# Triple-buffered score operands, with per-parity load semaphores and a reordered sync-engine DMA queue, in a fused cross-attention and MoE kernel

A Trainium2 kernel in raw Bass, reviewed for correctness before it was run.

## The reference

~~~python
import numpy as np
import jax
import jax.numpy as jnp
def _softmax(x, axis=-1):
    return jax.nn.softmax(x, axis=axis)
def _gelu(x):
    return jax.nn.gelu(x, approximate=True)
def _silu(x):
    return jax.nn.silu(x)
def _sigmoid(x):
    return jax.nn.sigmoid(x)
def _layernorm(x, axis=-1, eps=1e-05):
    m = jnp.mean(x, axis=axis, keepdims=True)
    v = jnp.var(x, axis=axis, keepdims=True)
    return (x - m) / jnp.sqrt(v + eps)
def _scatter_add(tgt, idx, src, axis=0):
    return tgt.at[idx].add(src)
def _segment_sum(src, seg, n):
    return jax.ops.segment_sum(src, seg, n)
kernel_name = 'mk_xattn_ffn_d1_seqx_r8_ce7f29'
def setup_inputs(seed: int=0):
    np.random.seed(seed)
    _w = jnp.asarray
    def _rec_inputs():
        import jax
        import jax.numpy as jnp
        _rk = jax.random.key(seed)
        x = 7.22e-05 + 1 * jax.random.normal(jax.random.fold_in(_rk, 1), (8, 256, 128), jnp.float32)
        _lenS = 256 - jax.random.randint(jax.random.fold_in(_rk, 7), (8,), 0, max(1, 256 // 4) + 1, jnp.int32)
        _lenS2 = 256 - jax.random.randint(jax.random.fold_in(_rk, 8), (8,), 0, max(1, 256 // 4) + 1, jnp.int32)
        _ctx_1024P = jax.random.normal(jax.random.fold_in(_rk, 11), (8, 16, 128), jnp.float32)
        _ctx_1024c = jax.random.dirichlet(jax.random.fold_in(_rk, 511), 0.3 * jnp.ones((16,), jnp.float32), (8, 256))
        _ctx_1024t = jnp.einsum('bsk,bkd->bsd', _ctx_1024c, _ctx_1024P)
        _ctx_1024t = _ctx_1024t * jax.lax.rsqrt(jnp.mean(jnp.square(_ctx_1024t)) + 1e-12) * 0.953939
        ctx_1024 = 4.13588e-05 + 0.999923 * (_ctx_1024t + 0.3 * jax.random.normal(jax.random.fold_in(_rk, 611), (8, 256, 128), jnp.float32))
        return (x, ctx_1024)
    x, ctx_1024 = _rec_inputs()
    def _L0_xattn_setup():
        import jax, jax.numpy as jnp
        import numpy as np
        EMBED = 128
        HEADS = 16
        HEAD_DIM = EMBED // HEADS
        key = jax.random.key(seed)
        ks = jax.random.split(key, 11)
        B, S, E = (4, 256, EMBED)
        scale = 1.0 / np.sqrt(E)
        inp = {'Q': jax.random.normal(ks[0], (B, S, E), jnp.float32), 'K': jax.random.normal(ks[1], (B, S, E), jnp.float32), 'V': jax.random.normal(ks[2], (B, S, E), jnp.float32), 'Wq': jax.random.normal(ks[3], (E, E), jnp.float32) * scale, 'Wk': jax.random.normal(ks[4], (E, E), jnp.float32) * scale, 'Wv': jax.random.normal(ks[5], (E, E), jnp.float32) * scale, 'Wo': jax.random.normal(ks[6], (E, E), jnp.float32) * scale, 'bq': jax.random.normal(ks[7], (E,), jnp.float32) * 0.01, 'bk': jax.random.normal(ks[8], (E,), jnp.float32) * 0.01, 'bv': jax.random.normal(ks[9], (E,), jnp.float32) * 0.01, 'bo': jax.random.normal(ks[10], (E,), jnp.float32) * 0.01}
        return inp
    _L0_xattn_all = _L0_xattn_setup()
    _L0_xattn_in = {k: v for k, v in _L0_xattn_all.items() if k in ('Wq', 'Wk', 'Wv', 'Wo', 'bq', 'bk', 'bv', 'bo')}
    del _L0_xattn_all
    def _L0_ffn_setup():
        import jax, jax.numpy as jnp
        import numpy as np
        H_DIM, E_DIM = (128, 64)
        N_SHARED, N_ROUTED, TOP_K = (2, 16, 4)
        B, S = (4, 256)
        key = jax.random.key(seed)
        ks = jax.random.split(key, 6)
        sc = 1.0 / np.sqrt(H_DIM)
        ec = 1.0 / np.sqrt(E_DIM)
        return {'x': jax.random.normal(ks[0], (B, S, H_DIM), dtype=jnp.float32), 'shared_up': jax.random.uniform(ks[1], (N_SHARED, E_DIM, H_DIM), jnp.float32, -sc, sc), 'shared_down': jax.random.uniform(ks[2], (N_SHARED, H_DIM, E_DIM), jnp.float32, -ec, ec), 'routed_up': jax.random.uniform(ks[3], (N_ROUTED, E_DIM, H_DIM), jnp.float32, -sc, sc), 'routed_down': jax.random.uniform(ks[4], (N_ROUTED, H_DIM, E_DIM), jnp.float32, -ec, ec), 'router_w': jax.random.uniform(ks[5], (N_ROUTED, H_DIM), jnp.float32, -sc, sc)}
    _L0_ffn_all = _L0_ffn_setup()
    _L0_ffn_in = {k: v for k, v in _L0_ffn_all.items() if k in ('shared_up', 'shared_down', 'routed_up', 'routed_down', 'router_w')}
    del _L0_ffn_all
    return {'x': x, 'ctx_1024': ctx_1024, 'L0_xattn_Wq': _L0_xattn_in['Wq'], 'L0_xattn_Wk': _L0_xattn_in['Wk'], 'L0_xattn_Wv': _L0_xattn_in['Wv'], 'L0_xattn_Wo': _L0_xattn_in['Wo'], 'L0_xattn_bq': _L0_xattn_in['bq'], 'L0_xattn_bk': _L0_xattn_in['bk'], 'L0_xattn_bv': _L0_xattn_in['bv'], 'L0_xattn_bo': _L0_xattn_in['bo'], 'L0_ffn_shared_up': _L0_ffn_in['shared_up'], 'L0_ffn_shared_down': _L0_ffn_in['shared_down'], 'L0_ffn_routed_up': _L0_ffn_in['routed_up'], 'L0_ffn_routed_down': _L0_ffn_in['routed_down'], 'L0_ffn_router_w': _L0_ffn_in['router_w']}
def reference(x, ctx_1024, L0_xattn_Wq, L0_xattn_Wk, L0_xattn_Wv, L0_xattn_Wo, L0_xattn_bq, L0_xattn_bk, L0_xattn_bv, L0_xattn_bo, L0_ffn_shared_up, L0_ffn_shared_down, L0_ffn_routed_up, L0_ffn_routed_down, L0_ffn_router_w):
    import jax
    import jax.numpy as jnp
    def _L0_xattn_ref(Q, K, V, Wq, Wk, Wv, Wo, bq, bk, bv, bo):
        import jax, jax.numpy as jnp
        import numpy as np
        EMBED = 128
        HEADS = 16
        HEAD_DIM = EMBED // HEADS
        B, S, E = Q.shape
        H, Dh = (HEADS, HEAD_DIM)
        q = (Q @ Wq.T + bq).reshape(B, S, H, Dh).transpose(0, 2, 1, 3)
        k = (K @ Wk.T + bk).reshape(B, S, H, Dh).transpose(0, 2, 1, 3)
        v = (V @ Wv.T + bv).reshape(B, S, H, Dh).transpose(0, 2, 1, 3)
        A = jnp.einsum('bhqd,bhkd->bhqk', q, k) / np.sqrt(Dh).astype(np.float32)
        causal = jnp.tril(jnp.ones((S, S), dtype=bool))
        A = jnp.where(causal, A, -jnp.inf)
        w = jax.nn.softmax(A, axis=-1)
        out = jnp.einsum('bhqk,bhkd->bhqd', w, v)
        out = out.transpose(0, 2, 1, 3).reshape(B, S, E)
        return out @ Wo.T + bo
    def _L0_ffn_ref(x, shared_up, shared_down, routed_up, routed_down, router_w):
        import jax, jax.numpy as jnp
        import numpy as np
        H_DIM, E_DIM = (128, 64)
        N_SHARED, N_ROUTED, TOP_K = (2, 16, 4)
        B, S = (4, 256)
        b, s, h = x.shape
        xt = x.reshape(-1, h)
        up_s = jnp.einsum('th,seh->tse', xt, shared_up)
        shared = jnp.einsum('tse,she->th', jax.nn.gelu(up_s, approximate=False), shared_down)
        probs = jax.nn.softmax(xt @ router_w.T, axis=-1)
        topk_p, topk_i = jax.lax.top_k(probs, TOP_K)
        gate = jnp.zeros_like(probs).at[jnp.arange(xt.shape[0])[:, None], topk_i].add(topk_p)
        up_r = jnp.einsum('th,reh->tre', xt, routed_up)
        act = jax.nn.gelu(up_r, approximate=False) * gate[:, :, None]
        routed = jnp.einsum('tre,rhe->th', act, routed_down)
        return (shared + routed).reshape(b, s, h)
    x = x + _L0_xattn_ref(_layernorm(x, axis=-1), ctx_1024, ctx_1024, L0_xattn_Wq, L0_xattn_Wk, L0_xattn_Wv, L0_xattn_Wo, L0_xattn_bq, L0_xattn_bk, L0_xattn_bv, L0_xattn_bo)
    x = x + _L0_ffn_ref(_layernorm(x, axis=-1), L0_ffn_shared_up, L0_ffn_shared_down, L0_ffn_routed_up, L0_ffn_routed_down, L0_ffn_router_w)
    return x
_drawn_inputs = setup_inputs
def setup_inputs(seed=0):
    import zlib
    import numpy as np
    out = dict(_drawn_inputs(seed))
    spreads = {}
    factors = {'L0_xattn_bq': 23.384, 'L0_xattn_bk': 64.0, 'L0_xattn_bv': 5.672, 'L0_xattn_bo': 5.415}
    for name, (base, spread) in spreads.items():
        noise = np.random.default_rng([zlib.crc32(name.encode()), seed]).standard_normal(out[name].shape)
        drawn = base * np.exp(spread * noise) if base else spread * noise
        out[name] = jnp.asarray(drawn.astype(out[name].dtype))
    for name, factor in factors.items():
        out[name] = (out[name] * factor).astype(out[name].dtype)
    return out
~~~

## The kernel before

This version passed the check below.

Parts that the change does not touch are left out, as marked.

~~~python
from contextlib import ExitStack
import numpy as np
import concourse.bass as bass
from concourse import mybir
F32 = mybir.dt.float32
F32R = mybir.dt.float32r
BF16 = mybir.dt.bfloat16
U32 = mybir.dt.uint32
ALU = mybir.AluOpType
ACT = mybir.ActivationFunctionType
AX = mybir.AxisListType.X
P = 128
BANK = 512
class Turn:
    def __init__(self, at, first, batches):
        self.at, self.first, self.batches = at, first, batches
    def batch(self, lag):
        c = self.at - lag
        return None if isinstance(c, int) and not 0 <= c < self.batches else c
    def side(self, lag):
        return (self.first - lag) % 2
def count(n):
    return max(n, 0) if isinstance(n, int) else n
def xattn_moe_kernel(nc, x, ctx_t, wq_t, wk_t, wv_t, wo_t, bq, bk, bv, bo, sup_t, rup_t, sdown, rdown, router_t,
                     ident, ident_bf, future, spread, expert_no, head_rows, out):
    NB, S, E = x.shape
    T = NB * S
    H, DH = 16, 8
    QB = S // P
    G, J = 4, 4
    UNITS = 12
    NR, TOPK = router_t.shape[1], 4
    NCH = (sup_t.shape[1] + rup_t.shape[1]) // P
    NTT = T // P
    NCT = T // BANK
    PAIRS = ((0, 3), (0, 4), (0, 5), (1, 3), (1, 4), (2, 3))
    MROWS, MROW0 = 2, 96
    VW = 32
    VSTEP = VW // DH
    LAST_LAG = 4
    X_PARTS = ((0, 2), (2, 4), (4, 8), (8, 12), (12, 16))
    QK_TICK = 1
    x_v = x.rearrange("b (t p) e -> p (b t) e", p=P)
    out_v = out.rearrange("b (t p) e -> p (b t) e", p=P)
    with ExitStack() as stack:
        def sb(name, shape, dt):
            return stack.enter_context(nc.sbuf_tensor("sb_" + name, shape, dt))
        def sem(name):
            return stack.enter_context(nc.semaphore("s_" + name))
        psum = stack.enter_context(nc.psum_tensor("psum", [P, 8, BANK], F32))
        BANK_M, MB, BANK_S, SB, BANK_PV, BANK_A, BANK_B = 0, 3, 3, 2, 5, 6, 7
# ... lines 52 to 73 left out
        first_exp = sb("first_exp", [P, 1], F32)
        ones_b = sb("ones_b", [MROWS * H, S], BF16)
        x2 = sb("x2", [P, NTT, E], F32)
        xn = sb("xn", [P, NTT, E], F32)
        xn_t = sb("xn_t", [E, T], F32)
        st1 = sb("st1", [P, NTT, 6], F32)
        mv1 = sb("mv1", [P, NTT, 2], F32)
        var1 = sb("var1", [P, NTT], F32)
        rs1 = sb("rs1", [P, NTT], F32)
        halfs = sb("halfs", [P, NTT], F32)
        ctx2 = [sb(f"ctx{s}", [E, S], F32) for s in range(2)]
        qk2 = [sb(f"qk{s}", [P, 6, S], BF16) for s in range(2)]
        qk_res = sb("qk_res", [P, 2, S], F32)
        qk_op = [sb(f"qk_op{s}", [P, H, 2, S], BF16) for s in range(2)]
        q_op, k_op = [o[:, :, 0, :] for o in qk_op], [o[:, :, 1, :] for o in qk_op]
        v_op = [sb(f"v_op{s}", [P, QB, H, VW], F32) for s in range(2)]
        mx = [sb(f"mx{s}", [P, QB, H], F32) for s in range(2)]
        m_parts = [sb(f"m_parts{h}", [P, QB, P // 8, H // 2], BF16) for h in range(2)]
        m_t = [sb(f"m_t{h}", [MROWS * H // 2, S], BF16) for h in range(2)]
        probs = [sb(f"probs{g}", [P, J * S + J * P], F32) for g in range(G)]
        up_f, dn_f = probs[2][:, 0:NCH * P], probs[3][:, 0:NCH * E]
        o_raw = sb("o_raw", [P, G, S], F32)
        num = sb("num", [P, S], F32)
        den = sb("den", [P, H * S // P], F32)
        rden = sb("rden", [P, H * S // P], F32)
        rden_h = sb("rden_h", [P, S], F32)
# ... lines 100 to 120 left out
        UP_BANKS, NF = 3, 4
        DOWN_LAG = 3
        gel = [probs[2 * (n // 3)][:, BANK * (n % 3):BANK * (n % 3) + BANK] for n in range(NF + 1)]
        hid = [probs[2 * (n // 3) + 1][:, BANK * (n % 3):BANK * (n % 3) + BANK] for n in range(NF + 1)]
        buf = [k % NF for k in range(NCH - 1)] + [NF]
        hid_h = [sb(f"hid_h{n}", [P, BANK], F32R) for n in range(NF + 1)]
        hid_l = [sb(f"hid_l{n}", [P, BANK], F32R) for n in range(NF + 1)]
        y_t = o_raw[:, 0:2, :].rearrange("p g q -> p (g q)")
        y = o_raw[:, 2:4, :].rearrange("p g (a e) -> p (g a) e", e=E)
        x_in = [sem(f"x_in{q}") for q in range(len(X_PARTS))]
        id_in, w_in, c_in, ff_in = sem("id_in"), sem("w_in"), sem("c_in"), sem("ff_in")
        zero_set, half_set, ones_set, ones_in, v_ones_set = (sem("zero_set"), sem("half_set"), sem("ones_set"),
                                                             sem("ones_in"), sem("v_ones_set"))
        zeros_set = [sem(f"zeros_set{s}") for s in range(2)]
        stats1, rstd1, xn_done, xnt_ps, xnt_read = sem("stats1"), sem("rstd1"), sem("xn_done"), sem("xnt_ps"), sem("xnt_read")
        resid = sem("resid")
        bv_spread, bv_ps, bo_done = sem("bv_spread"), sem("bv_ps"), sem("bo_done")
        pads_set = sem("pads_set")
        w_hi, w_lo, spr_set = sem("w_hi"), sem("w_lo"), sem("spr_set")
        ctx_in, ctx1_in = sem("ctx_in"), sem("ctx1_in")
        qk_ps, qk_hi, qk_less = sem("qk_ps"), sem("qk_hi"), sem("qk_less")
        qk_mid, qk_lo = sem("qk_mid"), sem("qk_lo")
        op_in = [sem(f"op_in{h}") for h in range(2)]
        v_ps, v_read = sem("v_ps"), sem("v_read")
        m_ps, m_max = sem("m_ps"), sem("m_max")
        m_split, mt_ps, mt_read = sem("m_split"), sem("mt_ps"), sem("mt_read")
        m_in = [sem(f"m_in{h}") for h in range(2)]
        s_ps, s_exp, s_mask = sem("s_ps"), sem("s_exp"), sem("s_mask")
        pv_ps, pv_read = sem("pv_ps"), sem("pv_read")
        num_in, den_in, rden_in = sem("num_in"), sem("den_in"), sem("rden_in")
        den_inv, rden_ps, att_done, o_ps, x2_done = sem("den_inv"), sem("rden_ps"), sem("att_done"), sem("o_ps"), sem("x2_done")
        stats2, rstd2, xn2_done = sem("stats2"), sem("rstd2"), sem("xn2_done")
        xn2t_ps, xn2t_read, xh_done, xl_done = sem("xn2t_ps"), sem("xn2t_read"), sem("xh_done"), sem("xl_done")
        r_ps, r_exp, r_step = sem("r_ps"), sem("r_exp"), sem("r_step")
        g_step, g_last = sem("g_step"), sem("g_last")
# ... lines 156 to 160 left out
        RSTEPS = 11
# ... lines 162 to 167 left out
        def early_chunk(turn, t):
            m = early.get((turn.at, t)) if isinstance(turn.at, int) else None
            return None if m is None else divmod(m, NCH)
        def last_scores(turn):
            return isinstance(turn.at, int) and turn.at == NB + 1
        def exp_units(turn, t):
            return [n for n in (2 * t, 2 * t + 1) if n < UNITS] if last_scores(turn) else [t]
        def sums(turn, t):
            c2, c3 = turn.batch(2), turn.batch(3)
            if last_scores(turn):
                steps = {1: [(c3, 3)], 3: [(c2, 0)], 4: [(c2, 1)], 6: [(c2, 2)], 7: [(c2, 3)]}
            elif isinstance(turn.at, int) and turn.at > NB + 1:
                steps = {}
            else:
                steps = {1: [(c3, 3)], 5: [(c2, 0)], 8: [(c2, 1)], 11: [(c2, 2)]}
            return [(c, g) for c, g in steps.get(t, []) if c is not None]
        def sums_read(turn, t):
# ... lines 185 to 189 left out
            else:
                steps = {1: [(c3, 1)], 9: [(c2, 0)]}
            return [(c, n) for c, n in steps.get(t, []) if c is not None]
        def projection(turn, t, unit):
            if isinstance(turn.at, int) and turn.at < 2:
                return {(0, unit): Turn(0, 0, NB), (0, UNITS - 1): Turn(1, 1, NB)}.get((turn.at, t))
            return turn if t == unit and turn.batch(0) is not None else None
        xn_units = {(0, 9): 1, (1, 4): 2, (1, 7): 3, (1, 10): 4}
        users = {
            BANK_A: [("qk", 0, qk_less, 2, 2), ("router", 4, r_step, RSTEPS, 5), ("v", 1, v_read, 1, 1), ("gates", 4, gt_read, 1, 2)],
            BANK_B: [("max1", 2, mt_read, 2, 2), ("xn2", 4, xh_done, 1, 1), ("max0", 1, mt_read, 2, 1), ("rden", 3, att_done, 1, 1),
                     ("o", 3, x2_done, 1, 1)],
        }
        def bank_free(turn, bank, step):
            order = users[bank]
            at = [u[0] for u in order].index(step)
            for back in range(1, 3 * len(order)):
                name, lag, reader, per, which = order[(at - back) % len(order)]
                c = Turn(turn.at - (0 if back <= at else 1 + (back - at - 1) // len(order)), 0, NB).batch(lag)
                if c is not None:
                    return reader, count(per * c + which)
            return None
        @block.sync
        def _(sp):
            def load_x(q):
                tiles = slice(*X_PARTS[q])
                sp.dma_start(x2[:, tiles, :], x_v[:, tiles, :]).then_inc(x_in[q], 16)
            def load_ctx(c, side, done):
                start = c * S
                sp.dma_start(ctx2[side][:, :], ctx_t[:, bass.ds(start, S)]).then_inc(done, 16)
            load_x(0)
            sp.dma_start(id_f[:, :], ident).then_inc(id_in, 16)
            for dst, src in ((wq_sb, wq_t), (wk_sb, wk_t), (bq_sb, bq), (bk_sb, bk)):
                sp.dma_start(dst[:, :], src).then_inc(w_in, 16)
            def operands(c, side, half):
                heads = slice(half * H // 2, (half + 1) * H // 2)
                rows = slice(half * P // 2, (half + 1) * P // 2)
                if isinstance(c, int) and c < 2:
                    sp.wait_ge(zeros_set[side], 2)
                sp.wait_ge(qk_lo, count(c + 1))
                if isinstance(c, int) and c == 1:
                    sp.wait_ge(m_ps, UNITS // 2 * half + 1)
                sp.wait_ge(s_ps, count(UNITS * (c - 2) + UNITS // 2 * (half + 1)))
                qk = qk2[side]
                for n, (a, b) in enumerate(PAIRS):
                    sp.dma_start(qk_op[side][DH * n:DH * n + DH, heads, :, :], qk[rows, a:b + 1:b - a, :]).then_inc(op_in[half], 16)
            def maxima(c, side, half):
                heads = slice(half * H // 2, (half + 1) * H // 2)
                sp.wait_ge(mt_read, count(2 * c + 1 + half))
                sp.dma_start(q_op[side][MROW0:MROW0 + MROWS, heads, :], m_t[half][:, :]).then_inc(m_in[half], 16)
            def turn_of(turn):
                c = turn.batch(0)
                if c is not None and not (isinstance(c, int) and c < 2):
                    sp.wait_ge(v_ps, count(c - 1))
                    load_ctx(c, turn.side(0), ctx_in)
                if isinstance(c, int) and c == 0:
                    load_ctx(0, 0, ctx_in)
                    load_x(1)
                    load_ctx(1, 1, ctx1_in)
                    sp.wait_ge(pads_set, 1)
                    for dst, src in ((id_b, ident_bf), (fut, future), (wv_sb, wv_t), (bv_sb, bv), (wo_sb, wo_t),
                                     (rw_sb, router_t), (hrow[0:H, :], head_rows), (exno, expert_no.partition_broadcast(P)),
                                     (bo_sb, bo.partition_broadcast(P))):
                        sp.dma_start(dst[:, :], src).then_inc(c_in, 16)
                    for q in range(2, len(X_PARTS)):
                        load_x(q)
                    for dst, src in ((up_f[:, 0:P], sup_t), (up_f[:, P:NCH * P], rup_t), (dn_f[:, 0:E], sdown),
                                     (dn_f[:, E:NCH * E].rearrange("p (c h) -> p c h", h=E), rdown), (spr_b[:, :, :], spread)):
                        sp.dma_start(dst, src).then_inc(ff_in, 16)
                c = turn.batch(1)
                if c is not None:
                    operands(c, turn.side(1), 1)
                c = turn.batch(2)
                if c is not None:
                    maxima(c, turn.side(2), 1)
                c = turn.batch(3)
                if c is not None:
                    sp.wait_ge(pv_read, count(2 * c + 2))
                    sp.wait_ge(den_inv, count(c))
                    sp.dma_start(den[:, :], o_raw[1:P:VW, :, :]).then_inc(den_in, 16)
                    sp.wait_ge(att_done, count(c))
                    sp.dma_start(num[:, :], o_raw[0:P:VSTEP, :, :]).then_inc(num_in, 16)
                c = turn.batch(3)
                if c is not None:
                    sp.wait_ge(den_inv, count(c + 1))
                    sp.wait_ge(rden_ps, count(c))
                    sp.dma_start(rden_h[0:H, :], rden[:, :]).then_inc(rden_in, 16)
                c = turn.batch(0)
                if c is not None:
                    operands(c, turn.side(0), 0)
                c = turn.batch(1)
                if c is not None:
                    maxima(c, turn.side(1), 0)
            attention(turn_of)
            with sp.Fori(0, NCT) as n:
                sp.wait_ge(y_done, n + 2)
                sp.dma_start(out_v[:, bass.ds(n * (BANK // P), BANK // P), :], y).then_inc(out_done, 16)
            sp.wait_ge(out_done, 16 * (NCT + 1))
        @block.gpsimd
        def _(pool):
            nc.gpsimd.memset(zero[:, :], 0.0).then_inc(zero_set, 1)
            nc.gpsimd.memset(halfs[:, :], -0.5).then_inc(half_set, 1)
            nc.gpsimd.memset(ones_b[:, :], 1.0).then_inc(ones_set, 1)
            def rstd_1(q):
                tiles = slice(*X_PARTS[q])
                pool.wait_ge(stats1, 2 * tiles.stop)
                nc.gpsimd.tensor_scalar(var1[:, tiles], mv1[:, tiles, 1], 1e-5, None, ALU.add).then_inc(rstd1, 1)
                pool.wait_ge(rstd1, 2 * q + 1)
                nc.gpsimd.tensor_tensor(rs1[:, tiles], var1[:, tiles], halfs[:, tiles], ALU.pow).then_inc(rstd1, 1)
            def lo_part(dst, full, high, n=slice(None)):
                return nc.gpsimd.tensor_tensor(dst[:, n], full[:, n], high[:, n].bitcast(F32), ALU.subtract)
            def select(c, t):
                g, u = divmod(t, 3)
                pool.wait_ge(s_exp, count(UNITS * c + t + 1))
                if u < 2:
                    v = probs[g][:, u * BANK:(u + 1) * BANK].rearrange("p (j q) -> p j q", j=2)[:, :, 0:P]
                else:
                    v = probs[g][:, J * S:J * S + J * P].rearrange("p (j q) -> p j q", j=J)
                nc.gpsimd.affine_select(out=v, in_=v, compare_op=ALU.is_ge, fill=0.0, base=0,
                                        pattern=[[0, v.shape[1]], [1, P]], channel_multiplier=-1).then_inc(s_mask, 1)
            def add_bo(q):
                tiles = slice(4 * q, 4 * q + 4)
                pool.wait_ge(xn_done, 4 * q + 4)
                pool.wait_ge(bo_done, 1)
                nc.gpsimd.tensor_tensor(x2[:, tiles, :], x2[:, tiles, :],
                                        bo_sb[:, :].unsqueeze(1).to_broadcast([P, 4, E]), ALU.add).then_inc(resid, 1)
            def project(turn):
                c = turn.batch(0)
                qk = qk2[turn.side(0)]
                pool.wait_ge(qk_mid, count(c + 1))
                nc.gpsimd.tensor_tensor(qk[:, 2:6:3, :], qk_res[:, :, :], qk[:, 1:5:3, :], ALU.subtract).then_inc(qk_lo, 1)
            def turn_of(turn):
                for t in range(UNITS):
                    c = turn.batch(4)
                    if t == 0 and c is not None:
                        pool.wait_ge(stats2, count(4 * c + 4))
                        nc.gpsimd.tensor_scalar(var2[:, :], mv2[:, :, 1], 1e-5, None, ALU.add).then_inc(rstd2, 1)
                        pool.wait_ge(rstd2, count(2 * c + 1))
                        nc.gpsimd.tensor_tensor(rs2[:, :], var2[:, :], halfs[:, 0:QB], ALU.pow).then_inc(rstd2, 1)
                    if t == 10 and c is not None:
                        pool.wait_ge(r_step, count(RSTEPS * (c + 1)))
                        nc.gpsimd.tensor_copy(g_parts[:, :, 0, :], gate[:, :, :]).then_inc(g_step, 1)
                        pool.wait_ge(g_step, count(c + 1))
                        nc.gpsimd.tensor_tensor(g_parts[:, :, 1, :], gate[:, :, :], g_parts[:, :, 0, :].bitcast(F32), ALU.subtract)\
                            .then_inc(g_last, 1)
                    c = turn.batch(2)
                    if c is not None:
                        for n in exp_units(turn, t):
                            select(c, n)
                    if isinstance(turn.at, int) and turn.at == 2 and t % 3 == 2:
                        add_bo(t // 3)
                    if isinstance(turn.at, int) and (turn.at, t) == (0, 9):
                        for q in range(2, len(X_PARTS)):
                            rstd_1(q)
                    p = projection(turn, t, QK_TICK + 1)
                    if p is not None:
                        project(p)
                    c = turn.batch(4)
                    if t == 6 and c is not None:
                        pool.wait_ge(xh_done, count(c + 1))
                        nc.gpsimd.tensor_tensor(xl[:, bass.ds(c * S, S)], xn2_t[:, :],
                                                xh[:, bass.ds(c * S, S)].bitcast(F32), ALU.subtract).then_inc(xl_done, 1)
                if not isinstance(turn.at, int):
                    return
                if turn.at == 0:
                    pool.wait_ge(ones_set, 1)
                    for side in range(2):
                        pool.wait_ge(zeros_set[side], 2)
                        pool.dma_start(k_op[side][MROW0:MROW0 + MROWS, :, :], ones_b[:, :]).then_inc(ones_in, 16)
                    pool.wait_ge(w_hi, 1)
                    lo_part(up_l, up_f, up_h).then_inc(w_lo, 1)
                if turn.at == 1:
                    pool.wait_ge(w_hi, 2)
                    lo_part(dn_l, dn_f, dn_h).then_inc(w_lo, 1)
            nc.gpsimd.memset(hrow[:, :], 0.0)
            nc.gpsimd.memset(rden_h[:, :], 0.0)
            for half in range(2):
                nc.gpsimd.memset(m_parts[half][:, :, :, :].rearrange("p a m h -> p (a m h)").bitcast(F32), 0.0)
            nc.gpsimd.memset(g_parts[:, :, :, :].rearrange("p a n r -> p (a n r)").bitcast(F32), 0.0)
            nc.gpsimd.memset(spr[:, :].bitcast(F32), 0.0).then_inc(pads_set, 1)
            pool.wait_ge(half_set, 1)
            nc.gpsimd.memset(qk_op[0][:, 0:H // 2, :, :].bitcast(F32), 0.0).then_inc(zeros_set[0], 1)
            rstd_1(0)
            nc.gpsimd.memset(qk_op[0][:, H // 2:H, :, :].bitcast(F32), 0.0).then_inc(zeros_set[0], 1)
            rstd_1(1)
            attention(turn_of)
        @block.scalar
        def _(act):
            act.sem_inc(gt_read, 1)
            def zeros_1(half):
                nc.scalar.copy(qk_op[1][:, half * H // 2:(half + 1) * H // 2, :, :].rearrange("p h n s -> p (h n s)"),
                               zero[:, :].to_broadcast([P, H * S])).then_inc(zeros_set[1], 1)
            act.wait_ge(zero_set, 1)
            nc.scalar.activation(first_exp[:, :], zero[:, :], ACT.Exp).then_inc(unused, 1)
# ... lines 384 to 394 left out
            def read_d(n):
                act.wait_ge(d_ps, (n + 1) * NCH)
                act.wait_ge(y_ps, n + 1)
                nc.scalar.copy(y_t, psum[:, 5, :]).then_inc(d_read, 1)
            def chunk(n, k, first):
                gelu(n, k)
                if k > 0:
                    high(n, k - 1)
                elif not first:
                    high(n - 1, NCH - 1)
                if k == DOWN_LAG - 1 and not first:
                    read_d(n - 1)
            def read_xn(q):
# ... lines 408 to 412 left out
                act.wait_ge(num_in, count(16 * c))
                act.wait_ge(den_in, count(16 * c))
                nc.scalar.copy(o_raw[:, 2 * n:2 * n + 2, :].rearrange("p g q -> p (g q)"), psum[:, BANK_PV, :])\
                    .then_inc(pv_read, 1)
            def read_maxima(c, half):
                act.wait_ge(mt_ps, count(2 * c + 1 + half))
                act.wait_ge(m_in[half], count(16 * c))
                nc.scalar.copy(m_t[half][:, :], psum[0:MROWS * H // 2, BANK_B, 0:S // 2].bitcast(BF16)).then_inc(mt_read, 1)
            def project(turn):
                c = turn.batch(0)
                act.wait_ge(qk_ps, count(c + 1))
                for half in range(2):
                    act.wait_ge(op_in[half], count(96 * (c - 1)))
                if isinstance(c, int) and c == 0:
                    act.wait_ge(w_in, 64)
                for n, bias in enumerate((bq_sb, bk_sb)):
                    nc.scalar.activation(qk2[turn.side(0)][:, 3 * n, :], psum[:, BANK_A, S * n:S * n + S], ACT.Identity,
                                         bias=bias[:, :]).then_inc(qk_hi, 1)
            def turn_of(turn):
                for t in range(UNITS):
                    c = turn.batch(2)
                    for n in exp_units(turn, t) if c is not None else []:
                        g, u = divmod(n, 3)
                        act.wait_ge(s_ps, count(UNITS * c + n + 1))
                        nc.scalar.activation(probs[g][:, u * BANK:(u + 1) * BANK], psum[:, BANK_S + n % SB, :], ACT.Exp,
                                             scale=float(DH) ** -0.5).then_inc(s_exp, 1)
                    if t == 0 and c is not None:
                        read_maxima(c, 1)
                    for c, n in sums_read(turn, t):
                        read_pv(c, n)
                    if isinstance(turn.at, int) and (turn.at, t) == (0, 9):
                        zeros_1(1)
                    p = projection(turn, t, QK_TICK)
# ... lines 446 to 500 left out
        def _(dve):
# ... lines 502 to 517 left out
            def finish(n):
                dve.wait_ge(y_ps, n + 2)
                dve.wait_ge(out_done, 16 * (n + 1))
                nc.vector.tensor_tensor(y, psum[:, BANK_B, :].rearrange("p (a e) -> p a e", e=E),
                                        x2[:, bass.ds(n * (BANK // P), BANK // P), :], ALU.add).then_inc(y_done, 1)
            def chunk(n, k, first):
                gated(n, k)
                if k > 0:
# ... lines 526 to 544 left out
            def split_maxima(c, side, half):
                heads = slice(half * H // 2, (half + 1) * H // 2)
                m = mx[side][:, :, heads]
                high, low = (m_parts[half][:, :, n, :] for n in range(2))
                dve.wait_ge(m_max, count(UNITS * c + UNITS // 2 * (half + 1)))
                dve.wait_ge(mt_ps, count(2 * c - 1 + half))
                nc.vector.tensor_scalar(high, m, -1.0, None, ALU.mult).then_inc(m_split, 1)
# ... lines 552 to 583 left out
            def project(turn):
                c = turn.batch(0)
                qk = qk2[turn.side(0)]
                dve.wait_ge(qk_lo, count(c))
                dve.wait_ge(qk_hi, count(2 * c + 2))
                for n, bias in enumerate((bq_sb, bk_sb)):
                    nc.vector.scalar_tensor_tensor(qk_res[:, n, :], psum[:, BANK_A, S * n:S * n + S], bias[:, :],
                                                   qk[:, 3 * n, :], ALU.add, ALU.subtract).then_inc(qk_less, 1)
                dve.wait_ge(qk_less, count(2 * c + 2))
                nc.vector.tensor_copy(qk[:, 1:5:3, :], qk_res[:, :, :]).then_inc(qk_mid, 1)
            def turn_of(turn):
                for t in range(UNITS):
                    c = turn.batch(1)
                    if c is not None:
                        g, u = divmod(t, 3)
                        dve.wait_ge(m_ps, count(UNITS * c + t + 1))
                        if u < 2:
                            src = psum[:, BANK_M + t % MB, :].rearrange("p (j k) -> p j k", j=2)
# ... lines 602 to 674 left out
        def _(pe):
# ... lines 676 to 680 left out
            def up(n, k):
# ... lines 682 to 688 left out
                if k > 0:
                    pe.wait_ge(hid_done, count(at - 1) if isinstance(at, int) else at - 1)
                    mm(psum[:, 3 + k % 2, :], spr[:, P * (k - 1):P * k], gate_t[:, cols], start=True, stop=True).then_inc(gate_ps, 1)
            def down(n, k):
# ... lines 693 to 701 left out
            def transpose_y(n):
# ... lines 703 to 706 left out
                last.then_inc(y_ps, 1)
            def chunk(n, k, first):
                up(n, k)
                if k >= DOWN_LAG:
                    down(n, k - DOWN_LAG)
                elif not first:
                    down(n - 1, NCH - DOWN_LAG + k)
                if k == DOWN_LAG and not first:
                    transpose_y(n - 1)
            def transpose_xn(q):
                a, b = X_PARTS[q]
                pe.wait_ge(xn_done, b)
                if q >= 2:
                    pe.wait_ge(xnt_read, q - 1)
                for n in range(b - a):
                    last = nc.tensor.transpose(psum[:, BANK_PV - q % 2, P * n:P * n + P], xn[:, a + n, :], id_f[:, :])
                last.then_inc(xnt_ps, 1)
            def max_unit(c, side, t):
                g, u = divmod(t, 3)
                if t % 6 == 0:
                    pe.wait_ge(op_in[t // 6], count(96 * (c + 1)))
                pe.wait_ge(m_max, count(UNITS * c + t - MB + 1))
                bank = psum[:, BANK_M + t % MB, :]
                if u < 2:
                    heads = [J * g + 2 * u, J * g + 2 * u + 1]
                    v = bank.rearrange("p (j k) -> p j k", j=2)
                    mm(v[:, :, P:2 * P], id_b[:, :], fut[:, :].unsqueeze(1).to_broadcast([P, 2, P]), start=True, stop=False,
                       skip_group_check=True)
                    for n, h in enumerate(heads):
                        last = mm(v[:, n, :], q_op[side][0:MROW0, h, P:2 * P], k_op[side][0:MROW0, h, :], start=False,
                                  stop=(n == 1), skip_group_check=True)
                else:
                    v = bank.rearrange("p (j k) -> p j k", j=J)
                    mm(v, id_b[:, :], fut[:, :].unsqueeze(1).to_broadcast([P, J, P]), start=True, stop=False,
                       skip_group_check=True)
                    for n in range(J):
                        last = mm(v[:, n, :], q_op[side][0:MROW0, J * g + n, 0:P], k_op[side][0:MROW0, J * g + n, 0:P],
                                  start=False, stop=(n == J - 1), skip_group_check=True)
                last.then_inc(m_ps, 1)
            def exp_unit(c, side, t):
                g, u = divmod(t, 3)
                if t % 6 == 0:
                    pe.wait_ge(m_in[t // 6], count(16 * (c + 1)))
                pe.wait_ge(s_exp, count(UNITS * c + t - SB + 1))
                bank = psum[:, BANK_S + t % SB, :]
                if u < 2:
                    for n in range(2):
                        h = J * g + 2 * u + n
                        last = mm(bank[:, S * n:S * n + S], k_op[side][:, h, 0:P], q_op[side][:, h, :], start=True, stop=True)
                else:
                    for n in range(J):
                        h = J * g + n
                        last = mm(bank[:, P * n:P * n + P], k_op[side][:, h, P:2 * P], q_op[side][:, h, P:2 * P],
                                  start=True, stop=True)
                last.then_inc(s_ps, 1)
            def pv(c, side, g):
                pe.wait_ge(s_mask, count(UNITS * c + 3 * g + 3))
                if g == 0:
                    pe.wait_ge(v_read, count(c + 1))
# ... lines 766 to 784 left out
            def project(turn):
                c = turn.batch(0)
                if isinstance(c, int) and c < 2:
                    pe.wait_ge((ctx_in, ctx1_in)[c], 16)
                else:
                    pe.wait_ge(ctx_in, 16 * c)
                wait_bank(turn, BANK_A, "qk")
                mm(psum[:, BANK_A, S:2 * S], wk_sb[:, :], ctx2[turn.side(0)][:, :], start=True, stop=True)
                if isinstance(c, int) and c == 0:
                    transpose_xn(0)
                if isinstance(c, int):
                    pe.wait_ge(xnt_read, c + 1 if c < 2 else c // 2 + 2)
                mm(psum[:, BANK_A, 0:S], wq_sb[:, :], xn_t[:, bass.ds(c * S, S)], start=True, stop=True).then_inc(qk_ps, 1)
            def turn_of(turn):
                for t in range(UNITS):
                    c = turn.batch(1)
                    if c is not None:
                        max_unit(c, turn.side(1), t)
                    c = turn.batch(2)
                    if c is not None:
                        for n in exp_units(turn, t):
                            exp_unit(c, turn.side(2), n)
                        if t == 0:
                            transpose_maxima(turn, c, 1)
                    for c, g in sums(turn, t):
                        pv(c, turn.side(3 if g == 3 and not (last_scores(turn) and t > 1) else 2), g)
                    p = projection(turn, t, QK_TICK)
                    if p is not None:
                        project(p)
                    c = turn.batch(4)
                    if t == 3 and c is not None:
                        pe.wait_ge(xn2_done, count(QB * (c + 1)))
                        wait_bank(turn, BANK_B, "xn2")
                        for a in range(QB):
# ... lines 819 to 849 left out
                    if t == 11 and c is not None:
# ... lines 851 to 855 left out
                        last.then_inc(gt_ps, 1)
                    if isinstance(turn.at, int) and (turn.at, t) in xn_units:
                        transpose_xn(xn_units[turn.at, t])
                    at = early_chunk(turn, t)
                    if at == (0, 0):
# ... lines 861 to 864 left out
                        pe.wait_ge(gt_read, BANK // S + 1)
                        pe.wait_ge(m_max, UNITS * NB)
                        pe.wait_ge(s_exp, UNITS * NB)
                    if at == (0, 1):
                        pe.wait_ge(pv_read, 2 * NB)
# ... lines 870 to 872 left out
                        pe.wait_ge(xl_done, 2 * BANK // S)
                        pe.wait_ge(gt_read, 2 * BANK // S + 1)
                    if at is not None:
                        chunk(*at, at[0] == 0)
                if not isinstance(turn.at, int):
                    return
                if turn.at == 0:
                    pe.wait_ge(c_in, 16 * 9)
                    pe.wait_ge(bv_spread, 1)
                    mm(psum[:, BANK_B, 0:E], bv_all[:, :], wo_sb[:, :], start=True, stop=True).then_inc(bv_ps, 1)
                    pe.wait_ge(bo_done, 1)
                if turn.at == 1:
                    pe.wait_ge(ones_in, 32)
                    pe.wait_ge(xnt_read, len(X_PARTS))
            pe.sem_inc(y_ps, 1)
            pe.sem_inc(y_done, 1)
            pe.sem_inc(out_done, 16)
            pe.wait_ge(id_in, 16)
            pe.wait_ge(w_in, 64)
            attention(turn_of)
            pe.wait_ge(xh_done, NB)
            for k in range(len(early) - NCH, NCH):
                chunk(1, k, False)
            pe.wait_ge(xl_done, NB)
            pe.wait_ge(gt_read, NB + 1)
# ... lines 898 to 903 left out
def kernel(x, ctx_1024, L0_xattn_Wq, L0_xattn_Wk, L0_xattn_Wv, L0_xattn_Wo, L0_xattn_bq, L0_xattn_bk, L0_xattn_bv,
# ... lines 905 to 908 left out
    nb, s, e = x.shape
    heads, dh = 16, 8
    n = np.arange(e).reshape(2, heads // 2, dh).transpose(0, 2, 1).reshape(-1)
    r = np.arange(e).reshape(4, 4, dh).transpose(1, 2, 0).reshape(-1)
    n_routed, ed, _ = L0_ffn_routed_up.shape
# ... lines 914 to 916 left out
    for c in range(pairs):
        for half in range(2):
            spread[:, 2 * c + half, c, ed * half:ed * half + ed] = 1.0
    head_rows = np.zeros((heads, 4, dh, 4), np.float32)
    for h in range(heads):
        head_rows[h, h // 4, :, h % 4] = 1.0
    future = np.where(np.arange(128)[None, :] > np.arange(128)[:, None], -1e30, 0.0)
# ... lines 924 to 948 left out
    for name, a in arrays.items():
        a = np.ascontiguousarray(a)
        given[f"in_{name}"] = a
        args.append(nc.dram_tensor(f"in_{name}", a.shape, mybir.dt.from_np(a.dtype), kind="ExternalInput").ap())
    args.append(nc.dram_tensor("out_0", (nb, s, e), mybir.dt.float32, kind="ExternalOutput").ap())
# ... lines 954 to 957 left out
~~~

## The change

The packed query/key operands `qk_op` go from two buffers to three, so the loads for a batch no longer wait for the score units of the batch two ahead. Batch `c` uses buffer `c % 3`. Load completion is counted on `op_in[side][half]`, one pair per batch parity, and both halves are now issued in the batch's own turn. GpSimd zeroes the third buffer and writes its rows of ones during start-up.

~~~diff
--- before.py
+++ after.py
@@ -18,8 +18,10 @@
         c = self.at - lag
         return None if isinstance(c, int) and not 0 <= c < self.batches else c
     def side(self, lag):
         return (self.first - lag) % 2
+    def ops(self, lag):
+        return (self.first - lag) % 3
 def count(n):
     return max(n, 0) if isinstance(n, int) else n
 def xattn_moe_kernel(nc, x, ctx_t, wq_t, wk_t, wv_t, wo_t, bq, bk, bv, bo, sup_t, rup_t, sdown, rdown, router_t,
                      ident, ident_bf, future, spread, expert_no, head_rows, out):
@@ -83,9 +85,9 @@
         halfs = sb("halfs", [P, NTT], F32)
         ctx2 = [sb(f"ctx{s}", [E, S], F32) for s in range(2)]
         qk2 = [sb(f"qk{s}", [P, 6, S], BF16) for s in range(2)]
         qk_res = sb("qk_res", [P, 2, S], F32)
-        qk_op = [sb(f"qk_op{s}", [P, H, 2, S], BF16) for s in range(2)]
+        qk_op = [sb(f"qk_op{s}", [P, H, 2, S], BF16) for s in range(3)]
         q_op, k_op = [o[:, :, 0, :] for o in qk_op], [o[:, :, 1, :] for o in qk_op]
         v_op = [sb(f"v_op{s}", [P, QB, H, VW], F32) for s in range(2)]
         mx = [sb(f"mx{s}", [P, QB, H], F32) for s in range(2)]
         m_parts = [sb(f"m_parts{h}", [P, QB, P // 8, H // 2], BF16) for h in range(2)]
@@ -130,18 +132,18 @@
         x_in = [sem(f"x_in{q}") for q in range(len(X_PARTS))]
         id_in, w_in, c_in, ff_in = sem("id_in"), sem("w_in"), sem("c_in"), sem("ff_in")
         zero_set, half_set, ones_set, ones_in, v_ones_set = (sem("zero_set"), sem("half_set"), sem("ones_set"),
                                                              sem("ones_in"), sem("v_ones_set"))
-        zeros_set = [sem(f"zeros_set{s}") for s in range(2)]
+        zeros_set = [sem(f"zeros_set{s}") for s in range(3)]
         stats1, rstd1, xn_done, xnt_ps, xnt_read = sem("stats1"), sem("rstd1"), sem("xn_done"), sem("xnt_ps"), sem("xnt_read")
         resid = sem("resid")
         bv_spread, bv_ps, bo_done = sem("bv_spread"), sem("bv_ps"), sem("bo_done")
         pads_set = sem("pads_set")
         w_hi, w_lo, spr_set = sem("w_hi"), sem("w_lo"), sem("spr_set")
         ctx_in, ctx1_in = sem("ctx_in"), sem("ctx1_in")
         qk_ps, qk_hi, qk_less = sem("qk_ps"), sem("qk_hi"), sem("qk_less")
         qk_mid, qk_lo = sem("qk_mid"), sem("qk_lo")
-        op_in = [sem(f"op_in{h}") for h in range(2)]
+        op_in = [[sem(f"op_in{s}{h}") for h in range(2)] for s in range(2)]
         v_ps, v_read = sem("v_ps"), sem("v_read")
         m_ps, m_max = sem("m_ps"), sem("m_max")
         m_split, mt_ps, mt_read = sem("m_split"), sem("mt_ps"), sem("mt_read")
         m_in = [sem(f"m_in{h}") for h in range(2)]
@@ -223,21 +225,20 @@
                 sp.dma_start(dst[:, :], src).then_inc(w_in, 16)
             def operands(c, side, half):
                 heads = slice(half * H // 2, (half + 1) * H // 2)
                 rows = slice(half * P // 2, (half + 1) * P // 2)
-                if isinstance(c, int) and c < 2:
-                    sp.wait_ge(zeros_set[side], 2)
-                sp.wait_ge(qk_lo, count(c + 1))
-                if isinstance(c, int) and c == 1:
-                    sp.wait_ge(m_ps, UNITS // 2 * half + 1)
-                sp.wait_ge(s_ps, count(UNITS * (c - 2) + UNITS // 2 * (half + 1)))
+                if c < 3:
+                    sp.wait_ge(zeros_set[c], 2)
+                sp.wait_ge(qk_lo, c + 1)
+                sp.wait_ge(s_ps, count(UNITS * (c - 2)))
+                sp.wait_ge(m_ps, count(UNITS * (c - 1)))
                 qk = qk2[side]
                 for n, (a, b) in enumerate(PAIRS):
-                    sp.dma_start(qk_op[side][DH * n:DH * n + DH, heads, :, :], qk[rows, a:b + 1:b - a, :]).then_inc(op_in[half], 16)
-            def maxima(c, side, half):
+                    sp.dma_start(qk_op[c % 3][DH * n:DH * n + DH, heads, :, :], qk[rows, a:b + 1:b - a, :]).then_inc(op_in[side][half], 16)
+            def maxima(c, half):
                 heads = slice(half * H // 2, (half + 1) * H // 2)
                 sp.wait_ge(mt_read, count(2 * c + 1 + half))
-                sp.dma_start(q_op[side][MROW0:MROW0 + MROWS, heads, :], m_t[half][:, :]).then_inc(m_in[half], 16)
+                sp.dma_start(q_op[c % 3][MROW0:MROW0 + MROWS, heads, :], m_t[half][:, :]).then_inc(m_in[half], 16)
             def turn_of(turn):
                 c = turn.batch(0)
                 if c is not None and not (isinstance(c, int) and c < 2):
                     sp.wait_ge(v_ps, count(c - 1))
@@ -255,32 +256,30 @@
                         load_x(q)
                     for dst, src in ((up_f[:, 0:P], sup_t), (up_f[:, P:NCH * P], rup_t), (dn_f[:, 0:E], sdown),
                                      (dn_f[:, E:NCH * E].rearrange("p (c h) -> p c h", h=E), rdown), (spr_b[:, :, :], spread)):
                         sp.dma_start(dst, src).then_inc(ff_in, 16)
-                c = turn.batch(1)
-                if c is not None:
-                    operands(c, turn.side(1), 1)
                 c = turn.batch(2)
                 if c is not None:
-                    maxima(c, turn.side(2), 1)
+                    maxima(c, 1)
                 c = turn.batch(3)
                 if c is not None:
                     sp.wait_ge(pv_read, count(2 * c + 2))
                     sp.wait_ge(den_inv, count(c))
                     sp.dma_start(den[:, :], o_raw[1:P:VW, :, :]).then_inc(den_in, 16)
                     sp.wait_ge(att_done, count(c))
                     sp.dma_start(num[:, :], o_raw[0:P:VSTEP, :, :]).then_inc(num_in, 16)
-                c = turn.batch(3)
-                if c is not None:
                     sp.wait_ge(den_inv, count(c + 1))
                     sp.wait_ge(rden_ps, count(c))
                     sp.dma_start(rden_h[0:H, :], rden[:, :]).then_inc(rden_in, 16)
                 c = turn.batch(0)
                 if c is not None:
                     operands(c, turn.side(0), 0)
                 c = turn.batch(1)
                 if c is not None:
-                    maxima(c, turn.side(1), 0)
+                    maxima(c, 0)
+                c = turn.batch(0)
+                if c is not None:
+                    operands(c, turn.side(0), 1)
             attention(turn_of)
             with sp.Fori(0, NCT) as n:
                 sp.wait_ge(y_done, n + 2)
                 sp.dma_start(out_v[:, bass.ds(n * (BANK // P), BANK // P), :], y).then_inc(out_done, 16)
@@ -351,10 +350,13 @@
                                                 xh[:, bass.ds(c * S, S)].bitcast(F32), ALU.subtract).then_inc(xl_done, 1)
                 if not isinstance(turn.at, int):
                     return
                 if turn.at == 0:
+                    for half in range(2):
+                        nc.gpsimd.memset(qk_op[2][:, half * H // 2:(half + 1) * H // 2, :, :].bitcast(F32), 0.0)\
+                            .then_inc(zeros_set[2], 1)
                     pool.wait_ge(ones_set, 1)
-                    for side in range(2):
+                    for side in range(3):
                         pool.wait_ge(zeros_set[side], 2)
                         pool.dma_start(k_op[side][MROW0:MROW0 + MROWS, :, :], ones_b[:, :]).then_inc(ones_in, 16)
                     pool.wait_ge(w_hi, 1)
                     lo_part(up_l, up_f, up_h).then_inc(w_lo, 1)
@@ -421,9 +423,9 @@
             def project(turn):
                 c = turn.batch(0)
                 act.wait_ge(qk_ps, count(c + 1))
                 for half in range(2):
-                    act.wait_ge(op_in[half], count(96 * (c - 1)))
+                    act.wait_ge(op_in[turn.side(0)][half], 96 * (c // 2))
                 if isinstance(c, int) and c == 0:
                     act.wait_ge(w_in, 64)
                 for n, bias in enumerate((bq_sb, bk_sb)):
                     nc.scalar.activation(qk2[turn.side(0)][:, 3 * n, :], psum[:, BANK_A, S * n:S * n + S], ACT.Identity,
@@ -723,9 +725,9 @@
                 last.then_inc(xnt_ps, 1)
             def max_unit(c, side, t):
                 g, u = divmod(t, 3)
                 if t % 6 == 0:
-                    pe.wait_ge(op_in[t // 6], count(96 * (c + 1)))
+                    pe.wait_ge(op_in[c % 2][t // 6], 96 * (c // 2 + 1))
                 pe.wait_ge(m_max, count(UNITS * c + t - MB + 1))
                 bank = psum[:, BANK_M + t % MB, :]
                 if u < 2:
                     heads = [J * g + 2 * u, J * g + 2 * u + 1]
@@ -798,13 +800,13 @@
             def turn_of(turn):
                 for t in range(UNITS):
                     c = turn.batch(1)
                     if c is not None:
-                        max_unit(c, turn.side(1), t)
+                        max_unit(c, turn.ops(1), t)
                     c = turn.batch(2)
                     if c is not None:
                         for n in exp_units(turn, t):
-                            exp_unit(c, turn.side(2), n)
+                            exp_unit(c, turn.ops(2), n)
                         if t == 0:
                             transpose_maxima(turn, c, 1)
                     for c, g in sums(turn, t):
                         pv(c, turn.side(3 if g == 3 and not (last_scores(turn) and t > 1) else 2), g)
@@ -881,9 +883,9 @@
                     pe.wait_ge(bv_spread, 1)
                     mm(psum[:, BANK_B, 0:E], bv_all[:, :], wo_sb[:, :], start=True, stop=True).then_inc(bv_ps, 1)
                     pe.wait_ge(bo_done, 1)
                 if turn.at == 1:
-                    pe.wait_ge(ones_in, 32)
+                    pe.wait_ge(ones_in, 48)
                     pe.wait_ge(xnt_read, len(X_PARTS))
             pe.sem_inc(y_ps, 1)
             pe.sem_inc(y_done, 1)
             pe.sem_inc(out_done, 16)
~~~

## The check

The check is the build for the chip, then a run in the instruction-level simulator with its race detector on. The run must end, and the outputs must be finite and agree with the reference within bounds. The ways it can end:

A. it passes
B. a data race: two accesses to the same memory (SBUF, PSUM or DRAM) that nothing orders, a PSUM bank conflict among them
C. a semaphore race: a wait that different increments can meet, or an increment or clear that is not ordered with a wait and can change what the wait sees
D. deadlock or hang: instructions wait on each other for ever, whether the build finds the cycle, the simulator stops, or the run times out
E. NaN or inf turns up in an output or on the way
F. wrong values: finite, but they differ from the reference by more than the check allows
G. a read of memory that was never written or still holds another tile's data, or an access out of bounds
H. the build refuses the kernel: no space, an operand or instruction that the hardware rules do not allow, or a check of the builder such as low-precision accumulation
I. the chip stops the program with an error

## The review, before the run

**Buffer reuse in `qk_op` (highest risk).** SP writes batch `c` into `qk_op[c % 3]`, last used by batch `c-3`. `sp.wait_ge(s_ps, count(UNITS * (c - 2)))` covers all 12 score units of batches 0..c-3. For c=3 that is 12, exactly batch 0. `m_ps >= 12*(c-1)` covers the max units through batch c-2. Both old readers are finished.

**Maxima rows.** `maxima` writes rows 96..97 of `q_op[c % 3]`. SP runs it after `operands(c, ...)`, so the same `s_ps` wait covers it. `max_unit` reads only rows `0:MROW0`, so nothing overlaps there.

**Index agreement.** SP uses `c % 3`, while PE uses `turn.ops(1)` and `turn.ops(2)`, that is `(first - lag) % 3`. These agree only if `first` equals `at`; a `first` already reduced modulo 2 would break them. The body of `attention` is not shown. The visible calls `Turn(0, 0, NB)` and `Turn(1, 1, NB)`, and a `side` that does its own `% 2`, suggest `first == at`. This place deserves the least trust.

**Integer batches.** `op_in[c % 2]` and `if c < 3` need Python integers. `attention(turn_of)` receives no engine on which to open a `Fori`, so an unrolled loop is likely.

**`op_in` counts.** Each half issues six DMAs of 16, so 96 per batch on its parity.
- PE waits `96 * (c // 2 + 1)`: 96 for c=0 and 1, 384 for c=6 and 7. This is the full sum each time.
- ACT waits `96 * (c // 2)` before overwriting `qk2[side]`, which means batch c-2 has been read out. DVE and Pool follow through `qk_hi` and `qk_mid`.
- Batch c's increments cannot disturb PE's wait for c-2, because SP first needs `m_ps >= 12*(c-1)`. They cannot disturb ACT's wait either, because SP needs `qk_lo >= c+1`, which comes after ACT's projection.
- The old `c == 1` guard on `m_ps` is unnecessary, since batches 0 and 1 no longer share a semaphore.

**Start-up of the third buffer.** Pool's two memsets raise `zeros_set[2]` to 2. SP waits for 2 before batch 2's loads. Pool waits for it before the ones DMA.
- `ones_in` receives 3×16 = 48, and PE waits 48 at the end of turn 1, before the first score unit in turn 2.
- Rows 48..95 and 98..127 keep their zeros. PE is ordered after the memset through SP and `op_in`.
- The memset slice and bitcast match those used for `qk_op[0]`.

**Deadlock.** In SP turn `at`, `operands(at, 0)` needs events from PE turn `at-1` plus the projection at tick 1 of turn `at`. Neither depends on later SP work. `operands(at, 1)` repeats waits already satisfied, so its new position cannot block the next `load_ctx`. `maxima(at-1, 0)` needs the half-0 transpose of turn `at`, whose operands were issued in turn `at-1`. Pool's added work precedes a wait on `zeros_set[1]`, which ACT provides at tick 9 of turn 0.

**Other orders kept.** Context loads keep `v_ps`. The `den`, `num` and `rden_h` DMAs keep their own waits. `m_t` keeps `mt_read` and `m_in`. None relied on the removed, stronger `s_ps` threshold. PSUM use and the arithmetic are unchanged.

**Space.** Each `qk_op` is 16·2·256·2 = 16 KiB per partition. Visible tensors come to about 144 KiB. Estimating the hidden ones (split weights about 18, `xh` and `xl` 16, gates about 8, spread about 6, small ones about 10) gives roughly 202 KiB. The Trainium skill's SBUF page puts usable space near 208 KiB per partition, so it should fit, though without much slack. Three more semaphores should fit in the 256 on the core, of which some are reserved.

Chances: A 73%, B 6%, C 4%, D 3%, E 1%, F 3%, G 1%, H 9%, I 0%.

Forecast: A

## The result

The version passed the check. It also gave the right result on a Trainium2 chip.

## An earlier try

An earlier version of this change failed with a semaphore race:

~~~text
SemaphoreRace: SP (I-100) increments semaphore 137:s_op_in0 from 96 to 112 and is not ordered after PE (I-2362)'s wait for it >= 96, which can be met by SP (I-82) (incremented it to 16), SP (I-83) (incremented it to 32), SP (I-84) (incremented it to 48), SP (I-85) (incremented it to 64), SP (I-86) (incremented it to 80), SP (I-87) (incremented it to 96) and also by SP (I-83) (incremented it to 32), SP (I-84) (incremented it to 48), SP (I-85) (incremented it to 64), SP (I-86) (incremented it to 80), SP (I-87) (incremented it to 96) and this update: on hardware the wait may pass after either.
~~~

From that version to this one:

~~~diff
--- before.py
+++ after.py
@@ -136,19 +136,19 @@
         zeros_set = [sem(f"zeros_set{s}") for s in range(3)]
         stats1, rstd1, xn_done, xnt_ps, xnt_read = sem("stats1"), sem("rstd1"), sem("xn_done"), sem("xnt_ps"), sem("xnt_read")
         resid = sem("resid")
         bv_spread, bv_ps, bo_done = sem("bv_spread"), sem("bv_ps"), sem("bo_done")
         pads_set = sem("pads_set")
         w_hi, w_lo, spr_set = sem("w_hi"), sem("w_lo"), sem("spr_set")
         ctx_in, ctx1_in = sem("ctx_in"), sem("ctx1_in")
         qk_ps, qk_hi, qk_less = sem("qk_ps"), sem("qk_hi"), sem("qk_less")
         qk_mid, qk_lo = sem("qk_mid"), sem("qk_lo")
-        op_in = [sem(f"op_in{h}") for h in range(2)]
+        op_in = [[sem(f"op_in{s}{h}") for h in range(2)] for s in range(2)]
         v_ps, v_read = sem("v_ps"), sem("v_read")
         m_ps, m_max = sem("m_ps"), sem("m_max")
         m_split, mt_ps, mt_read = sem("m_split"), sem("mt_ps"), sem("mt_read")
         m_in = [sem(f"m_in{h}") for h in range(2)]
         s_ps, s_exp, s_mask = sem("s_ps"), sem("s_exp"), sem("s_mask")
         pv_ps, pv_read = sem("pv_ps"), sem("pv_read")
         num_in, den_in, rden_in = sem("num_in"), sem("den_in"), sem("rden_in")
         den_inv, rden_ps, att_done, o_ps, x2_done = sem("den_inv"), sem("rden_ps"), sem("att_done"), sem("o_ps"), sem("x2_done")
         stats2, rstd2, xn2_done = sem("stats2"), sem("rstd2"), sem("xn2_done")
@@ -224,21 +224,22 @@
             for dst, src in ((wq_sb, wq_t), (wk_sb, wk_t), (bq_sb, bq), (bk_sb, bk)):
                 sp.dma_start(dst[:, :], src).then_inc(w_in, 16)
             def operands(c, side, half):
                 heads = slice(half * H // 2, (half + 1) * H // 2)
                 rows = slice(half * P // 2, (half + 1) * P // 2)
                 if c < 3:
                     sp.wait_ge(zeros_set[c], 2)
                 sp.wait_ge(qk_lo, c + 1)
                 sp.wait_ge(s_ps, count(UNITS * (c - 2)))
+                sp.wait_ge(m_ps, count(UNITS * (c - 1)))
                 qk = qk2[side]
                 for n, (a, b) in enumerate(PAIRS):
-                    sp.dma_start(qk_op[c % 3][DH * n:DH * n + DH, heads, :, :], qk[rows, a:b + 1:b - a, :]).then_inc(op_in[half], 16)
+                    sp.dma_start(qk_op[c % 3][DH * n:DH * n + DH, heads, :, :], qk[rows, a:b + 1:b - a, :]).then_inc(op_in[side][half], 16)
             def maxima(c, half):
                 heads = slice(half * H // 2, (half + 1) * H // 2)
                 sp.wait_ge(mt_read, count(2 * c + 1 + half))
                 sp.dma_start(q_op[c % 3][MROW0:MROW0 + MROWS, heads, :], m_t[half][:, :]).then_inc(m_in[half], 16)
             def turn_of(turn):
                 c = turn.batch(0)
                 if c is not None and not (isinstance(c, int) and c < 2):
                     sp.wait_ge(v_ps, count(c - 1))
                     load_ctx(c, turn.side(0), ctx_in)
@@ -417,19 +418,19 @@
                     .then_inc(pv_read, 1)
             def read_maxima(c, half):
                 act.wait_ge(mt_ps, count(2 * c + 1 + half))
                 act.wait_ge(m_in[half], count(16 * c))
                 nc.scalar.copy(m_t[half][:, :], psum[0:MROWS * H // 2, BANK_B, 0:S // 2].bitcast(BF16)).then_inc(mt_read, 1)
             def project(turn):
                 c = turn.batch(0)
                 act.wait_ge(qk_ps, count(c + 1))
                 for half in range(2):
-                    act.wait_ge(op_in[half], count(96 * (c - 1)))
+                    act.wait_ge(op_in[turn.side(0)][half], 96 * (c // 2))
                 if isinstance(c, int) and c == 0:
                     act.wait_ge(w_in, 64)
                 for n, bias in enumerate((bq_sb, bk_sb)):
                     nc.scalar.activation(qk2[turn.side(0)][:, 3 * n, :], psum[:, BANK_A, S * n:S * n + S], ACT.Identity,
                                          bias=bias[:, :]).then_inc(qk_hi, 1)
             def turn_of(turn):
                 for t in range(UNITS):
                     c = turn.batch(2)
                     for n in exp_units(turn, t) if c is not None else []:
@@ -719,19 +720,19 @@
                 pe.wait_ge(xn_done, b)
                 if q >= 2:
                     pe.wait_ge(xnt_read, q - 1)
                 for n in range(b - a):
                     last = nc.tensor.transpose(psum[:, BANK_PV - q % 2, P * n:P * n + P], xn[:, a + n, :], id_f[:, :])
                 last.then_inc(xnt_ps, 1)
             def max_unit(c, side, t):
                 g, u = divmod(t, 3)
                 if t % 6 == 0:
-                    pe.wait_ge(op_in[t // 6], count(96 * (c + 1)))
+                    pe.wait_ge(op_in[c % 2][t // 6], 96 * (c // 2 + 1))
                 pe.wait_ge(m_max, count(UNITS * c + t - MB + 1))
                 bank = psum[:, BANK_M + t % MB, :]
                 if u < 2:
                     heads = [J * g + 2 * u, J * g + 2 * u + 1]
                     v = bank.rearrange("p (j k) -> p j k", j=2)
                     mm(v[:, :, P:2 * P], id_b[:, :], fut[:, :].unsqueeze(1).to_broadcast([P, 2, P]), start=True, stop=False,
                        skip_group_check=True)
                     for n, h in enumerate(heads):
                         last = mm(v[:, n, :], q_op[side][0:MROW0, h, P:2 * P], k_op[side][0:MROW0, h, :], start=False,
~~~

## Why

**Load semaphores.** The earlier try decides this place. It counted every batch's loads on one `op_in[half]`. Each batch adds six increments of 16, so the reported step "from 96 to 112" is the seventh increment, the first of batch 1. The wait for 96 is `max_unit` of batch 0 at t=0.

Nothing ordered the two. The kernel before had held batch 1 back with `sp.wait_ge(m_ps, UNITS // 2 * half + 1)`, and the earlier try dropped that line. Its `s_ps` threshold for c=1 is `count(-12)`, which is 0. `qk_lo >= 2` does not help either. `projection` maps `(0, UNITS - 1)` to `Turn(1, 1, NB)`, so PE projects batch 1 in turn 0, ahead of batch 0's max units in turn 1.

The Trainium skill's DMA page gives the mechanism. The engines of a DMA finish independently, and two DMAs in flight on one semaphore can fill each other's count.

In this version batch 1 counts on `op_in[1]`, so that pair no longer exists. The added `m_ps` wait is 0 for c=1 and plays no part there. The split by parity alone removes the reported race.

**Later increments on the same semaphore.** Batch c's loads share a semaphore with batch c-2's. `sp.wait_ge(m_ps, count(UNITS * (c - 1)))` puts them after all max units of batch c-2, hence after both PE waits at t=0 and t=6. For c >= 2 `qk_lo >= c + 1` appears to imply the same. PE projects batch c at tick 1 of turn c, after the whole of turn c-1, where batch c-2's max units stand. Whether the `m_ps` line is needed was not run.

**ACT's wait.** `96 * (c // 2)` is exactly what earlier batches of the same parity add. Batch c's own loads wait for `qk_lo >= c + 1`, which follows ACT's activations through `qk_hi`, `qk_less` and `qk_mid`. They therefore come after this wait.

**Buffer reuse.** Batch c overwrites `qk_op[c % 3]`, whose last reader is batch c-3. `s_ps >= 12*(c-2)` covers all its score units. The same PE order through `qk_lo` implies this too. Indexing with `c % 2` under the same waits would have let batch c overwrite operands that the score units of batch c-2 read in turn c (not run).

**Buffer choice.** SP uses `c % 3`, PE uses `(first - lag) % 3`. If `first` had been reduced modulo 2, PE would have read another batch's operands. The right result shows that they agree.

**Start-up.** `exp_unit` reads all 128 partitions of `k_op`, so the zeros and the ones rows both count. Batch 2's loads wait for `zeros_set[2]`, which Pool raises to 2. Three ones DMAs give 48, and PE waits for 48. With 32 left in place, two of the three could meet the wait (not run).

**Queue order.** `operands(c, side, 1)` has the same waits as half 0, with no term in `half`. Standing after `maxima` of the batch before, it puts no new wait on the queue, though its own loads stand behind that `mt_read` wait. PE first needs them at t=6 of the next turn. The run ended.

**Not settled.** The evidence does not show how much SBUF is left, nor whether the third buffer saves time.

## On a chip

The version gave the right result on a Trainium2 chip, so little stays open, but the run shown does not try every arrival order of DMA completions. By the Trainium skill's DMA page the engines of one DMA finish independently, so safety for other timings rests on the waits in the code and on the race detector's pass.

## The review in hindsight

The forecast was right. The deciding step was the `op_in` count: each parity's wait equals the full sum of increments so far, and "batches 0 and 1 no longer share a semaphore" is the point on which the earlier try failed. The review gave that split as the reason why the `c == 1` guard could go.

One step was right but could have gone further. It gave the `m_ps` wait, and for buffer reuse the `s_ps` wait, as what orders SP behind PE. For c >= 2 `qk_lo >= c + 1` already appears to carry that order, since PE projects batch c after the whole of turn c-1. Seeing this would have marked batch 1, projected early in turn 0, as the one batch whose loads this chain does not put behind the previous batch's `max_unit` wait at t=0.

The build confirmed that the buffers fit, but not the estimate of 202 KiB.

## What to carry to other kernels

When a change adds buffers so that loads run further ahead, check the completion semaphore as well as the buffer. The removed wait may also have kept the next load's increments away from a pending wait. Count which DMAs can be in flight on one semaphore, give each such slot its own, and check that a slot's next load is ordered after the waits for its last one. Work out the first trips separately, because thresholds clamped to 0 and work projected early can leave them without the ordering that later trips get.
